# A change to a kernel

A Trainium2 kernel in Tile. Each change is traced through the code before it is run; then its result is given, and at the end why.

## The inputs

The reference program's inputs, by name, type and shape:

~~~text
x: float32 [16, 112, 256]
ctx_1024: float32 [16, 375, 256]
L0_xattn_Wq: float32 [256, 256]
L0_xattn_bq: float32 [256]
L0_xattn_Wk: float32 [256, 256]
L0_xattn_bk: float32 [256]
L0_xattn_Wv: float32 [256, 256]
L0_xattn_bv: float32 [256]
L0_ffn_w_router: float32 [256, 8]
L0_ffn_w_gating: float32 [256, 8]
L0_ffn_w_gate: float32 [8, 256, 1024]
L0_ffn_w_up: float32 [8, 256, 1024]
L0_ffn_w_down: float32 [8, 1024, 256]
~~~

## The kernel

This version passes the check below. Parts that the changes do not touch are left out, as marked.

~~~python
from contextlib import ExitStack
import concourse.bass as bass
import concourse.tile as tile
from concourse import mybir
from concourse.masks import make_identity
from concourse._compat import with_exitstack
F32 = mybir.dt.float32
FR = mybir.dt.float32r
AF = mybir.ActivationFunctionType
ALU = mybir.AluOpType
ET = mybir.EngineType
AX = mybir.AxisListType
PSUM = bass.MemoryType.PSUM
X_A11, X_A12, X_A22, X_S1, X_S2, X_S3, X_S4 = range(7)
W_B11, W_B22, W_B21, W_T1, W_T2, W_T3, W_T4 = range(7)
PROD = {
    1: (X_A11, W_B11),
    2: (X_A12, W_B21),
    3: (X_S4, W_B22),
    4: (X_A22, W_T4),
    5: (X_S1, W_T1),
    6: (X_S2, W_T2),
    7: (X_S3, W_T3),
}
class Line:
    LAG = {"PE": 0.2, "SP": 0.1}
    SECOND = 0.5
    def __init__(self, rings):
        self.ops = []
        self.writers = {}
        self.uses = {}
        self.rings = rings
        self.made = {r: [] for r in rings}
        self.home = {}
    def op(self, eng, cost, pri, emit, reads=(), writes=(), new=(), waits=(), kb=0, port=False):
        n = len(self.ops)
        if not isinstance(eng, tuple):
            eng, cost, go = (eng,), (cost,), emit
            emit = lambda e: go()
# ... lines 40 to 51 left out
    def run(self):
        ops = self.ops
        end, on, free = {}, {}, {}
        left = set(range(len(ops)))
        line = []
        wire = 2.0
        def gone(k):
            u = self.uses[k]
            return max(end[i] for i in u) if all(i in end for i in u) else None
        def room(ring, tag, now):
            r = self.rings[ring]
            made = self.made[ring]
            if isinstance(r, int):
                if len(made) < r:
                    return 0.0, len(made)
                t = gone(made[-r])
                return (None, None) if t is None else (t, len(made))
            best = (None, None)
            for name in r if tag is None else (tag if isinstance(tag, tuple) else (tag,)):
                last = [k for k in made if self.home[k] == name]
                t = gone(last[-1]) if last else 0.0
                if t is not None and (best[0] is None or max(t, now) <= best[0]):
                    best = (max(t, now), name)
            return best
        while left:
            ready = {}
            for n in left:
                engs, costs, pri, emit, deps, new, kb, port = ops[n]
                if any(d not in end for d in deps):
                    continue
                for e, cost in zip(engs, costs):
                    t = max(
                        (end[d] + (0.0 if on[d] == e else self.LAG.get(on[d], 0.1)) for d in deps), default=0.0
                    )
                    homes = {}
                    for ring, key, *tag in new:
                        r, home = room(ring, tag[0] if tag else None, max(t, free.get(e, 0.0)) - 0.1)
                        if r is None:
                            t = None
                            break
                        t = max(t, r + 0.1 if r else r)
                        homes[key] = home
                    if t is not None:
                        if port:
                            t = max(t, free.get("port", 0.0))
                        if e != engs[0]:
                            t += self.SECOND
                        ready.setdefault(e, []).append((t, pri, n, homes, cost))
            best = None
            for e, c in ready.items():
                at = max(free.get(e, 0.0), min(x[0] for x in c))
                x = min((x for x in c if x[0] <= at + 0.02), key=lambda x: (x[1], x[2]))
                if best is None or at < best[0]:
                    best = (at, e, x)
# ... lines 106 to 142 left out
):
    nc = tc.nc
    P = 128
    B, TQ, D = x.shape
    TK = cx.shape[1]
    E, _, FF = w_gate.shape
    KC = D // P
    NJ = FF // (2 * P)
    NT = B * TQ
    KT = 125
    NK = TK // KT
    G = 4
    GT = G * TQ
    NH = 2
    HT = NT // NH
    HB = B // NH
    N = HT // 2
    NTT = HT // P
    SCALE = 1.0 / 16.0
    EPS = 1e-5
    out_f = out.rearrange("b t d -> (b t) d")
    cpool = ctx.enter_context(tc.tile_pool(name="const", bufs=1))
    fpool = ctx.enter_context(tc.tile_pool(name="ffn", bufs=2))
    spool = ctx.enter_context(tc.tile_pool(name="small", bufs=3))
    pspool = ctx.enter_context(tc.tile_pool(name="ps", bufs=1, space=PSUM))
    ctx.enter_context(tc.manual_schedule(engines={ET.PE, ET.DVE, ET.Activation, ET.Pool}))
    V, GP = nc.vector, nc.gpsimd
    PASSES = ((0, 0), (0, 1), (1, 0))
    def f(t):
        return t.bitcast(F32)
    def psum(tag, name):
        return pspool.tile([P, 512], F32, tag=tag, name=name)
    def shaped(t, shape):
        n = 1
        for d in shape[1:]:
            n *= d
        v = t[: shape[0], :n]
        return v.rearrange("p (a b) -> p a b", a=shape[1]) if len(shape) == 3 else v
    BUFS = {"w": 8, "d": 4, "hhi": 4, "hlo": 4, "s": 11, "v1": 2, "raw": 3, "rawd": 2, "tt": 2, "y": 3}
    AHEAD = {"w": 32, "d": 16, "hhi": 48, "hlo": 32}
    def buf(tag, shape, name, dtype=F32):
        if tag in AHEAD:
            fpool.tile([P, AHEAD.pop(tag)], F32, tag=f"ahead_{tag}", name=f"ahead_{tag}", bufs=1)
        return fpool.tile(shape, dtype, tag=tag, name=name, bufs=BUFS[tag])
# ... lines 187 to 189 left out
    ident = cpool.tile([P, P], F32, name="ident")
    make_identity(nc, ident)
    nhalf = cpool.tile([P, G], F32, name="nhalf")
    nc.vector.memset(nhalf, -0.5)
    warm = cpool.tile([P, G], F32, name="warm")
    ones = cpool.tile([1, P], F32, name="ones")
    nc.vector.memset(ones, 1.0)
    xs_hi = [[cpool.tile([P, N], FR, name=f"xs_hi{h}{i}") for i in range(7)] for h in range(NH)]
    xs_lo = [[cpool.tile([P, N], FR, name=f"xs_lo{h}{i}") for i in range(7)] for h in range(NH)]
    pairs = [(h, b, min(2, NTT - 2 * b)) for h in range(NH) for b in range((NTT + 1) // 2)]
    accs = {(h, b): cpool.tile([P, n, D], F32, name=f"acc{h}{b}") for h, b, n in pairs}
    acc = [accs[h, b][:, i, :] for h, b, n in pairs for i in range(n)]
    cw = cpool.tile([P, NT // P, E], F32, name="cw")
    r_sb = cpool.tile([P, KC], F32, name="r_sb")
    bqk_b = cpool.tile([P, 1], F32, name="bqk_b")
    wr = cpool.tile([P, KC, 2 * E], F32, name="wr")
    WF = 2 * 7 * P
# ... lines 207 to 224 left out
    b_b = buf("rawd", [P, 2, D], "b_b")
    wv = buf("rawd", [P, KC, D], "wv")
    junk = acc[-1]
    bkb = buf("y", [P, D], "bkb").rearrange("p (k q) -> p k q", k=KC)
    def blocks_of_x(h, c0, c1):
        return [x1T[h][:, k, s * N + c0 : s * N + c1] for s in range(2) for k in range(KC)]
    def sum_x(h, i, c0=0, c1=N):
        a11, a12, a21, a22 = blocks_of_x(h, c0, c1)
        s1, s2, s3, s4 = (sx[:, k, c0:c1] for k in range(4))
        o, u, v, op = {
            X_S1: (s1, a21, a22, ALU.add), X_S2: (s2, s1, a11, ALU.subtract),
            X_S3: (s3, a11, a21, ALU.subtract), X_S4: (s4, a12, s2, ALU.subtract),
        }[i]
        nc.vector.tensor_tensor(o, u, v, op=op)
    def block_x(h, i, c0, c1):
        a11, a12, a21, a22 = blocks_of_x(h, c0, c1)
        blocks = {X_A11: a11, X_A12: a12, X_A22: a22}
        return blocks[i] if i in blocks else sx[:, i - X_S1, c0:c1]
    def split_hi(h, i, c0=0, c1=N):
        nc.scalar.copy(xs_hi[h][i][:, c0:c1], block_x(h, i, c0, c1))
    def split_lo(h, i, c0=0, c1=N):
        nc.gpsimd.tensor_sub(xs_lo[h][i][:, c0:c1], block_x(h, i, c0, c1), f(xs_hi[h][i][:, c0:c1]))
    steps = [(e, h, j, m) for e in range(E) for h in range(NH) for j in range(NJ) for m in range(2)]
    PER = 2 * NJ
    NW = E * PER
    wts = {}
    wds = {}
    raws = {}
    rawds = {}
    tts = {}
    def load_raw(k):
        e, i = divmod(k, PER)
        j, m = divmod(i, 2)
        fs = slice(2 * j * P, (2 * j + 2) * P)
        raw = buf("raw", [P, 4, P], f"raw{k}")
        nc.sync.dma_start(
            raw.rearrange("p (k s) f -> p k (s f)", k=KC),
            (w_gate, w_up)[m][e, :, fs].rearrange("(k p) f -> p k f", p=P),
        )
        raws[k] = raw
    def load_rawd(q):
        e, j = divmod(q, NJ)
        fs = slice(2 * j * P, (2 * j + 2) * P)
        rawds[q] = buf("rawd", [P, 2, D], f"rawd{q}")
        nc.sync.dma_start(rawds[q], w_down[e, fs, :].rearrange("(s p) d -> p s d", p=P))
    def load_t(k):
        b12, b11, b22, b21 = (raws[k][:, i, :] for i in range(4))
        tt = buf("tt", [P, 4, P], f"tt{k}")
        t1, t2, t3, t4 = (tt[:, i, :] for i in range(4))
        nc.gpsimd.tensor_sub(t1, b12, b11)
        nc.gpsimd.tensor_sub(t3, b22, b12)
        nc.gpsimd.tensor_sub(t2, b22, t1)
        nc.gpsimd.tensor_sub(t4, b21, t2)
        tts[k] = tt
    def wparts(k):
        return ((slice(0, 3), raws[k][:, 1:4]), (slice(3, 7), tts[k]))
    def load_hi(k, part):
        if k not in wts:
            t = buf("w", [P, 2, 7, P], f"w{k}", FR)
            wts[k] = (t[:, 0], t[:, 1])
        d, w = wparts(k)[part]
        nc.scalar.copy(wts[k][0][:, d], w)
    def load_lo(k, *parts):
        for part in parts or (0, 1):
            d, w = wparts(k)[part]
            nc.gpsimd.tensor_sub(wts[k][1][:, d], w, f(wts[k][0][:, d]))
    def load_d(q, *parts):
        for part in parts or (0, 1):
            if part == 0:
                t = buf("d", [P, 2, 2, D], f"wd{q}", FR)
                wds[q] = (t[:, 0], t[:, 1])
                nc.scalar.copy(t[:, 0], rawds[q])
            else:
                nc.gpsimd.tensor_sub(wds[q][1], rawds[q], f(wds[q][0]))
    todo = {}
    def plan(n, what, k):
        todo.setdefault((n, what), []).append(k)
    EARLY = 3
    for k in range(NW):
        e, i = divmod(k, PER)
        if e == 0:
            if i < EARLY:
                continue
            n = i - 2
            if i > EARLY:
                plan(n - 2, "raw", k)
        else:
            n = 2 * PER * (e - 1) + PER + (2, 4, 6, 7, 8, 10, 12, 13)[i]
            plan(n - 2, "raw", k)
        if k > EARLY:
            plan(n - 1, "t", k)
        plan(n, "hi", k)
        plan(n + 1, "lo", k)
    for q in range(E * NJ):
        e, j = divmod(q, NJ)
        if q == 0:
            continue
        n = 2 * j + 1 if e == 0 else 2 * PER * (e - 1) + PER + 2 * j + 7
        plan(n - 3, "rawd", q)
        plan(n, "d", q)
    def due(n, what, *more):
        for k in todo.pop((n, what), ()):
            {"raw": load_raw, "rawd": load_rawd, "t": load_t, "lo": load_lo, "d": load_d,
             "hi": load_hi}[what](k, *more)
    downs = []
    banks = {}
    done = {}
    def down_group():
        n, h, q, fi, t, hs, first, last = downs.pop(0)
        e = q // NJ
        if (h, e) not in banks:
            banks[(h, e)] = {}
        bk_ = banks[(h, e)]
        opening = t // 2 not in bk_
        if opening:
            gather(t // 2)
            bk_[t // 2] = psum(f"D{t // 2}", f"pd{h}_{e}_{t // 2}")
        pd = bk_[t // 2][:, (t % 2) * D : (t % 2 + 1) * D]
        for s, (a, w) in enumerate(PASSES):
            nc.tensor.matmul(
                pd, hs[a][:, t * P : (t + 1) * P], wds[q][w][:, fi, :],
                start=(opening and s == 0), stop=(last and s == 2), skip_group_check=True,
            )
        if last:
            done.setdefault(t // 2, []).append((h, e, t, pd))
    def gather(bank):
        if len(done.get(bank, ())) < min(2, NTT - 2 * bank):
            return
        for h, e, t, pd in done.pop(bank):
            tt = h * NTT + t
            nc.vector.scalar_tensor_tensor(
                acc[tt], pd, cw[:, tt, e : e + 1], acc[tt], op0=ALU.mult, op1=ALU.add
            )
        if e == E - 1:
            t0 = (h * NTT + 2 * bank) * P
            a = accs[h, bank]
            nc.sync.dma_start(
                out_f[t0 : t0 + a.shape[1] * P, :].rearrange("(t p) d -> p t d", p=P), a
            )
    def prod(n, ps, i, start, stop):
        e, h, j, m = steps[n]
        w_ = wts[e * PER + 2 * j + m]
        xi, wi = PROD[i]
        for s, (w, a) in enumerate(PASSES):
            nc.tensor.matmul(
                ps, w_[w][:, wi, :], (xs_hi, xs_lo)[a][h][xi],
                start=(start and s == 0), stop=(stop and s == 2), skip_group_check=True,
            )
    KEEP = 7
    def unwritten(d):
        n, _, _, fi, t = d[:5]
        halves = ((0,), (0, 1), (1,))[(t > 2) + (t > 3)]
        return n == newest[0] and any(f"hlo{T}{1 - fi}" in carry for T in halves)
    newest = [None]
    owed = [0]
    def fill(k, old_only=False):
        owed[0] += k
        while owed[0] and len(downs) > KEEP and not unwritten(downs[0]) and not (
            old_only and downs[0][0] == newest[0]
        ):
            down_group()
            owed[0] -= 1
        if len(downs) <= KEEP:
            owed[0] = 0
    sg = {}
    def tmp(tag, n):
        return buf(tag, [P, N], f"{tag}_{n}")
    def silu(n, blk, src, own=True):
        s = src if own else tmp("s", f"{n}s{blk[0]}")
        nc.scalar.activation(s, src, AF.Silu)
        sg[blk] = s
    carry = {}
    def finish(*names):
        for name in names:
            if name in carry:
                carry.pop(name)()
    def parts(hid, blk):
        T, F = blk
        return [t[:, T * N : (T + 1) * N] for t in hid[F]]
    def keep_hidden(hid, blk):
        hi, lo = parts(hid, blk)
        s = sg[blk]
        nc.scalar.copy(hi, s)
        carry["hlo%d%d" % blk] = lambda: nc.vector.tensor_sub(lo, s, f(hi))
    waiting = []
    def offer(n=1):
        while n and waiting:
            try:
                next(waiting[0])
                n -= 1
            except StopIteration:
                waiting.pop(0)
    def begin(n):
        for what in ("lo", "raw", "rawd", "t"):
            due(n, what)
        hi_now = todo.pop((n, "hi"), ())
        def hi(part):
            for k in hi_now:
                load_hi(k, part)
        hid = None
        if n % 2:
            hid = [
                (buf("hhi", [P, HT], f"hhi{n}_{F}", FR), buf("hlo", [P, HT], f"hlo{n}_{F}", FR)) for F in range(2)
            ]
        return hi, hid
    def leave(hid, blk):
        hi, lo = parts(hid, blk)
        s = sg[blk]
        carry["hhi%d%d" % blk] = lambda: nc.scalar.copy(hi, s)
        carry["hlo%d%d" % blk] = lambda: nc.vector.tensor_sub(lo, s, f(hi))
    def hide(blk, src):
        nc.vector.tensor_mul(sg[blk], sg[blk], src)
    def second_step():
        n = 1
        hi, hid = begin(n)
        pb, pc, pe = (psum(t, f"p{t}{n}")[:, :N] for t in "BCE")
        pa = e0["pa1"]
        offer()
        finish("silu01")
        prod(n, pb, 6, True, True)
        w16 = tmp("s", f"{n}w")
        nc.vector.tensor_add(w16, e0["v11"], pb)
        newest[0] = n
        offer()
        hi(0)
        prod(n, pc, 5, True, False)
        prod(n, pa, 2, False, True)
        hi(1)
        due(n, "d")
        prod(n, pe, 7, True, True)
        u3 = tmp("s", f"{n}u")
        nc.vector.tensor_add(u3, w16, pe)
        c22 = tmp("s", f"{n}c22")
        nc.vector.tensor_add(c22, u3, pc)
        prod(n, pb, 4, True, True)
        nc.vector.tensor_add(u3, u3, pb)
        hide((0, 0), pa)
        offer(2)
        keep_hidden(hid, (0, 0))
        prod(n, pc, 3, False, True)
        nc.vector.tensor_add(w16, w16, pc)
        hide((1, 1), c22)
        leave(hid, (1, 1))
        offer(2)
        hide((1, 0), u3)
        leave(hid, (1, 0))
        hide((0, 1), w16)
        leave(hid, (0, 1))
        queue_downs(n, hid)
    def step(n):
        e, h, j, m = steps[n]
        up = m == 1
        hi, hid = begin(n)
        pb, pc, pe = (psum(t, f"p{t}{n}")[:, :N] for t in "BCE")
        pa = psum("A", f"pA{n}")[:, :N]
        if up:
            gather(2)
            gather(3)
        offer()
        prod(n, pa, 1, True, False)
        nc.scalar.copy(pb, pa)
        offer()
        prod(n, pc, 5, True, False)
        p5 = tmp("v1", f"{n}p5")
        nc.scalar.copy(p5, pc)
        if up:
            newest[0] = n
        else:
            if n > 2:
                finish("hhi11", "hlo00", "hlo01")
            gather(0)
        fill(2, not up)
        prod(n, pb, 6, False, True)
        nc.scalar.copy(pe, pb)
        w16 = tmp("v1", f"{n}w")
        nc.vector.tensor_copy(w16, pb)
        if n == 2:
            hi(0)
        finish("hhi01", "hhi11", "hhi10")
        if n > 2:
            hi(0)
        offer()
        prod(n, pa, 2, False, True)
        if up:
            hide((0, 0), pa)
            hi(1)
            due(n, "d")
        else:
            silu(n, (0, 0), pa, False)
            hi(1)
        prod(n, pc, 3, False, True)
        c12 = tmp("s", f"{n}c12")
        nc.vector.tensor_add(c12, w16, pc)
        offer()
        fill(1, not up)
        prod(n, pe, 7, False, False)
        if up:
            keep_hidden(hid, (0, 0))
        else:
            silu(n, (0, 1), c12)
        c22 = tmp("s", f"{n}c22")
        nc.vector.tensor_add(c22, p5, pe)
        offer()
        if up:
            hide((0, 1), c12)
            keep_hidden(hid, (0, 1))
        else:
            finish("hlo00", "hlo01", "hlo11", "hlo10")
        fill(4, not up)
        if not up:
            gather(1)
        prod(n, pe, 4, False, True)
        if up:
            hide((1, 1), c22)
            leave(hid, (1, 1))
            hide((1, 0), pe)
            leave(hid, (1, 0))
            queue_downs(n, hid)
        else:
            silu(n, (1, 1), c22)
            silu(n, (1, 0), pe, False)
        offer()
    def queue_downs(n, hid):
        e, h, j, m = steps[n]
        order = [(0, t) for t in range(3)] + [(1, t) for t in range(NTT)] + [(0, t) for t in range(3, NTT)]
        seen = set()
        for F, t in order:
            last = j == NJ - 1 and t in seen
            seen.add(t)
            downs.append((n, h, e * NJ + j, 1 - F, t, hid[F], j == 0, last))
    BANKS = ("A", "B", "C", "E", "D0", "D1", "D2", "D3")
    line = Line({
        "bank": BANKS, "xg": 3, "ctx": 11, "xnT0": 1, "xnT1": 1, "qk0": 2, "qk1": 2, "ctT": 6, "p": 2,
        "pT": 3, "aT": 2, "x1": 3, "x1n": 2, "tt": 2, "raw": 3,
    })
    op = line.op
    banks_of = {}
    def copy_on(e, out, src):
        if e == "ACT":
            nc.scalar.copy(out, src)
        else:
            nc.vector.tensor_copy(out, src)
    EITHER = ("ACT", "DVE")
    def bank(key, shape):
        if key not in banks_of:
            name = "_".join(str(x) for x in key)
            banks_of[key] = psum(line.home[key], f"ps_{name}")
        return shaped(banks_of[key], shape)
    def own(bufs, key):
        return bufs[line.home[key] % len(bufs)]
    def many(name, *shape):
        return cpool.tile([P, *shape], F32, name=name)
    stx, mvx = many("stx", B, nc.vector.BN_STATS_DIM), many("mvx", B, nc.vector.BN_AGGR_DIM)
    st1, mv1 = many("st1", B, nc.vector.BN_STATS_DIM), many("mv1", B, nc.vector.BN_AGGR_DIM)
    rsx, nmx, rs1, nm1, cs = (many(n, B) for n in ("rsx", "nmx", "rs1", "nm1", "cs"))
    low, total = (many(n, B) for n in ("low", "total"))
    def load(pri, kb, emit, key, new=(), queue="SP"):
        op(queue, 0.45, pri, emit, writes=(key,), new=new, kb=kb)
    def row(queue, t, v):
        queue.dma_start(t[:1], v.rearrange("(o d) -> o d", o=1))
    def weight(queue, t, w):
        queue.dma_start(t, w.rearrange("(c p) d -> p c d", p=P))
    def load_router():
        nc.sync.dma_start(wr[:, :, :E], w_router.rearrange("(c p) e -> p c e", p=P))
        nc.sync.dma_start(wr[:, :, E:], w_gating.rearrange("(c p) e -> p c e", p=P))
    def load_x(g):
        nc.sync.dma_start(own(xg_b, ("xg", g)), x[g * G : (g + 1) * G].rearrange("b t d -> t b d"))
    def load_ctx(b):
        t = own(ctx_b, ("ctx", b))
        src = cx[b].rearrange("(p c) d -> p c d", c=NK)
        nc.sync.dma_start(t[:TQ], src[:TQ])
        nc.sync.dma_start(t[TQ:], src[TQ:])
    def load_x0(i):
        t = own(xg_b, ("xg", 0))
        nc.sync.dma_start(t[:, i : i + 2, :], x[i : i + 2].rearrange("b t d -> t b d"))
    def x_loaded(g):
        if g:
            op("SP", 0.45, 4 * g - 6, lambda: load_x(g), new=(("xg", ("xg", g)),), kb=448)
            return
        op("SP", 0.45, -22, lambda: load_x0(0), writes=("x0",), new=(("xg", ("xg", 0)),), kb=224)
        op("SP", 0.45, -22, lambda: load_x0(2), writes=(("xg", 0),), kb=224)
    def ctx_loaded(b):
        op("SP", 0.85, b - 3.5, lambda: load_ctx(b), new=(("ctx", ("ctx", b)),), kb=375)
    WARM = 7
    def idle():
        t = psum("A", "idle")
        for _ in range(WARM):
            nc.tensor.matmul(t, zero[:, :P], zero, start=True, stop=True)
    op("PE", 0.43 * WARM + 1.2, -50, idle)
    x_loaded(0)
    load(-19, 256, lambda: weight(nc.scalar, wn[:, 0], Wq), "wn0", queue="ACT")
    load(-18, 256, lambda: weight(nc.sync, wn[:, 1], Wk), "wn1")
    load(-17, 1, lambda: row(nc.scalar, b_b[:, 0], bq), "bq0", queue="ACT")
    load(-17, 1, lambda: row(nc.scalar, b_b[:, 1], bk), "bk0", queue="ACT")
    load(-17, 1, lambda: row(nc.scalar, bv_b, bv), "bv0", queue="ACT")
    op("ACT", 1.5, -16, lambda: nc.scalar.activation(warm, nhalf, AF.Exp), writes=("exp",))
    ctx_loaded(0)
    ctx_loaded(1)
    load(-1.9, 256, lambda: weight(nc.sync, wv, Wv), "wv")
    load(1.0, 16, load_router, "wr")
    for b in range(2, B):
        ctx_loaded(b)
    for g in range(1, B // G):
        x_loaded(g)
    def spread(name, t, pri):
        k = ("b", name)
        op("PE", 0.45, pri, lambda: nc.tensor.matmul(bank(k, [P, D]), ones, t[:1], start=True, stop=True),
           reads=(name + "0",), new=(("bank", k),))
        op("ACT", 0.38, pri, lambda: nc.scalar.copy(t, bank(k, [P, D])), reads=(k,), writes=(name,))
    spread("bk", b_b[:, 1], -15)
    spread("bq", b_b[:, 0], -14)
    spread("bv", bv_b, -13)
    def turn_bias():
        for j in range(KC):
            nc.tensor.transpose(bank(("bkb",), [P, D])[:, j * P : (j + 1) * P], b_b[:, 1, j * P : (j + 1) * P], ident)
    op("PE", 0.22, -12, turn_bias, reads=("bk",), new=(("bank", ("bkb",)),))
    op("ACT", 0.38, -5, lambda: nc.scalar.copy(bkb.rearrange("p k q -> p (k q)"), bank(("bkb",), [P, D])),
       reads=(("bkb",),), writes=("bkb",))
    def turned(s, j):
        k = ("w", s, j)
        def turn():
            for i in range(KC):
                nc.tensor.transpose(
                    bank(k, [P, D])[:, i * P : (i + 1) * P], wn[:, s, i, j * P : (j + 1) * P], ident
                )
        op("PE", 0.22, -10, turn, reads=(f"wn{s}",), new=(("bank", k),))
        op("ACT", 0.31, -10, lambda: nc.scalar.copy(wT[:, s, j, :], bank(k, [P, D])),
           reads=(k,), writes=(("wT", s, j),))
    def joined(i):
        k = ("m", i)
        def join():
            for j in range(KC):
                nc.tensor.matmul(
                    bank(k, [P, D]), wT[:, 0, j, i * P : (i + 1) * P], wT[:, 1, j, :],
                    start=(j == 0), stop=(j == KC - 1),
                )
        op("PE", 0.87, -9, join, reads=[("wT", s, j) for s in range(2) for j in range(KC)],
           new=(("bank", k),))
        op("ACT", 0.37, -9,
           lambda: nc.scalar.activation(m_sb[:, i, :], bank(k, [P, D]), AF.Copy, scale=SCALE),
           reads=(k,), writes=("m",))
    def dotted(u, v, out, key, *reads):
        def dot():
            nc.vector.tensor_tensor_reduce(
                out=junk, in0=u, in1=v, scale=SCALE, scalar=0.0, op0=ALU.mult, op1=ALU.add,
                accum_out=out,
            )
        op("DVE", 0.52, -4, dot, reads=reads, writes=(key,), port=True)
    def key_bias():
        for j in range(KC):
            nc.tensor.matmul(
                bank(("vb",), [P, D]), bkb[:, j, :], wT[:, 0, j, :],
                start=(j == 0), stop=(j == KC - 1),
            )
# ... lines 679 to 692 left out
    def group(g):
# ... lines 694 to 696 left out
        def stats(i):
            b = g * G + i
            nc.vector.bn_stats(stx[:TQ, b, :], xt()[:, i, :])
            nc.vector.bn_aggr(mvx[:TQ, b, :], stx[:TQ, b, :])
        for part in ((0, 1), (2, 3)) if g == 0 else (range(G),):
# ... lines 702 to 706 left out
            op("DVE", 0.18, pri,
               lambda of=of: nc.vector.tensor_scalar_add(rsx[:TQ, of], mvx[:TQ, of, 1], EPS),
               reads=(("st", *k),), writes=(("va", *k),))
            op("POOL", 0.55 + 0.165 * (len(part) - 1), pri,
               lambda of=of, n=len(part): nc.gpsimd.tensor_tensor(
                   rsx[:TQ, of], rsx[:TQ, of], nhalf[:TQ, :n], op=ALU.pow),
               reads=(("va", *k),), writes=(("rs", *k),))
# ... lines 714 to 717 left out
        def norm(i):
            if i % 2 == 0:
                xn_t[g, i // 2] = buf("tt", [TQ, 2, D], f"xn{g}_{i}")
            b = g * G + i
            if g == 0 and i % 2:
                nc.vector.tensor_scalar(
                    xn_t[g, i // 2][:, i % 2, :], xt()[:, i, :], mvx[:TQ, b, 0:1], rsx[:TQ, b : b + 1],
# ... lines 725 to 731 left out
        for i in range(G):
            key = ("xn", g, i // 2)
            by_dve = g == 0 and i % 2
            reads = [("nm", g, i), "x0" if g == 0 and i < 2 else ("xg", g)]
            if i % 2:
                reads.append(("xno", g, i // 2))
# ... lines 738 to 748 left out
        def turn(k):
            for i in range(G):
                nc.tensor.transpose(
                    bank(("xT", g, k), [P, GT])[:, i * TQ : (i + 1) * TQ],
                    xn_t[g, i // 2][:, i % 2, k * P : (k + 1) * P], ident[:TQ, :TQ],
                )
# ... lines 755 to 759 left out
        def project(m):
            for k in range(KC):
                nc.tensor.matmul(
                    bank(("qk", g, m, 0), [P, GT]), m_sb[:, k, m * P : (m + 1) * P], xnT_b[k],
                    start=(k == 0), stop=(k == KC - 1),
                )
# ... lines 766 to 773 left out
        def bias(i):
            b = g * G + i
            nc.vector.tensor_tensor_reduce(
                out=junk[:TQ], in0=xn_t[g, i // 2][:, i % 2, :], in1=v_b[:TQ], scale=1.0, scalar=0.0,
                op0=ALU.mult, op1=ALU.add, accum_out=cs[:TQ, b : b + 1],
            )
# ... lines 780 to 785 left out
    def batch(b):
        g, i = divmod(b, G)
        some = (BANKS[4:],) if b >= B - 2 else ()
        col = slice(b, b + 1)
        ct = lambda: own(ctx_b, ("ctx", b))
# ... lines 791 to 796 left out
        def turn(k):
            for c in range(NK):
                nc.tensor.transpose(
                    bank(("cT", b, k), [P, TK])[:, c * KT : (c + 1) * KT],
                    ct()[:, c, k * P : (k + 1) * P], ident[:KT, :KT],
                )
# ... lines 803 to 806 left out
        def score():
            for k in range(KC):
                nc.tensor.matmul(
                    bank(("sc", b), [TQ, TK]), own(qk_b[k], ("qk", g, k))[:, i * TQ : (i + 1) * TQ], ctT(k),
                    start=(k == 0), stop=(k == KC - 1),
                )
        op("PE", 1.33, b, score, reads=(("ctT", b, 0), ("ctT", b, 1), ("qk", g, 0), ("qk", g, 1)),
           new=(("bank", ("sc", b), *some),))
        op("DVE", 0.57, b,
           lambda: nc.vector.reduce_max(top(), bank(("sc", b), [TQ, TK]), axis=AX.X, negate=True),
# ... lines 817 to 825 left out
        def turn_p():
            for c in range(NK):
                nc.tensor.transpose(
                    bank(("pp", b), [KT, NK, TQ])[:, c, :], p()[:, c * KT : (c + 1) * KT], ident[:TQ, :TQ]
                )
        op("PE", 0.33, b, turn_p, reads=(("p", b),), new=(("bank", ("pp", b), *some),))
        op(EITHER, (0.45, 0.48), b, lambda e: copy_on(e, pT(), bank(("pp", b), [KT, NK, TQ])),
           reads=(("pp", b),), new=(("pT", ("pT", b)),))
        op("DVE", 0.16, b, lambda: nc.vector.reciprocal(total[:TQ, col], total[:TQ, col]),
           reads=(("p", b),), writes=(("rl", b),))
        def mix_ctx():
            for k in range(KC):
                for c in range(NK):
                    nc.tensor.matmul(
                        bank(("aa", b), [P, KC, TQ])[:, k, :], ct()[:, c, k * P : (k + 1) * P], pT()[:, c, :],
                        start=(c == 0), stop=(c == NK - 1),
                    )
        op("PE", 1.35, b, mix_ctx, reads=(("pT", b), ("ctx", b)), new=(("bank", ("aa", b), *some),))
        op(EITHER, (0.36, 0.4), b, lambda e: copy_on(e, aT()[:, 0], bank(("aa", b), [P, KC, TQ])),
           reads=(("aa", b),), new=(("aT", ("aT", b)),))
# ... lines 846 to 848 left out
        def project():
            for k in range(KC):
                for s, (a, w) in enumerate(PASSES):
                    nc.tensor.matmul(
                        bank(("po", b), [TQ, D]), aT()[:, a, k, :], (wv_hi, wv_lo)[w][:, k, :],
                        start=(k == 0 and s == 0), stop=(k == KC - 1 and s == 2),
                    )
        op("PE", 0.75, b, project, reads=(("aT", b), ("aTl", b), "wvb"), new=(("bank", ("po", b), *some),))
        op("DVE", 0.5, b,
           lambda: nc.vector.scalar_tensor_tensor(
# ... lines 859 to 861 left out
        def keep():
            t0 = b * TQ
            while t0 < (b + 1) * TQ:
                tt, p0 = divmod(t0, P)
                n = min(P - p0, (b + 1) * TQ - t0)
                nc.sync.dma_start(acc[tt][p0 : p0 + n, :], x1()[t0 - b * TQ : t0 - b * TQ + n, :])
                t0 += n
        op("SP", 0.9, b - 10, keep, reads=(("x1", b),), kb=112)
        def stats():
            nc.vector.bn_stats(st1[:TQ, b, :], x1())
            nc.vector.bn_aggr(mv1[:TQ, b, :], st1[:TQ, b, :])
            nc.vector.tensor_scalar_add(rs1[:TQ, col], mv1[:TQ, b, 1:2], EPS)
            nc.vector.tensor_scalar_mul(nm1[:TQ, col], mv1[:TQ, b, 0:1], -1.0)
# ... lines 875 to 879 left out
        def norm():
            t[0] = buf("y", [TQ, D], f"x1n{b}")
            nc.scalar.activation(
                t[0], x1(), AF.Identity, bias=nm1[:TQ, col], scale=rs1[:TQ, col]
            )
# ... lines 885 to 888 left out
        def turn_x1():
            for k in range(KC):
                nc.tensor.transpose(
                    bank(("xx", b), [P, KC, TQ])[:, k, :], t[0][:, k * P : (k + 1) * P], ident[:TQ, :TQ]
                )
        op("PE", 0.21, b, turn_x1, reads=(("x1n", b),), new=(("bank", ("xx", b), *some),))
        h, at = divmod(b, HB)
        op(EITHER, (0.36, 0.4), b,
# ... lines 897 to 903 left out
    lgs = [spool.tile([P, NTT, 2, E], F32, tag=f"lg{h}", name=f"lg{h}", bufs=1) for h in range(NH)]
    lmx = spool.tile([P, NTT, 2], F32, tag="lmx", name="lmx", bufs=1)
    lpr = spool.tile([P, NTT, E], F32, tag="lpr", name="lpr", bufs=1)
    lps = spool.tile([P, NTT], F32, tag="lps", name="lps", bufs=1)
    def route(h):
# ... lines 909 to 911 left out
        def logits(j):
            for k in range(KC):
                nc.tensor.matmul(
                    bank(key, [P, NTT, 2 * E])[:, j, :], x1T[h][:, k, j * P : (j + 1) * P], wr[:, k, :],
                    start=(k == 0), stop=(k == KC - 1),
                )
        for j in range(NTT):
            b0, b1 = j * P // TQ, (j * P + P - 1) // TQ
            op("PE", 0.46, pri, lambda j=j: logits(j),
               reads=["wr"] + [("x1T", h * HB + b) for b in range(b0, b1 + 1)] + ([key] if j else []),
               writes=((key,) if j else ()), new=(() if j else (("bank", key, *((BANKS[4:],) if h else ())),)))
        op("ACT", 0.26, pri,
           lambda: nc.scalar.copy(lg, bank(key, [P, NTT, 2 * E]).rearrange("p j (s e) -> p j s e", s=2)),
           reads=(key,), writes=(("l", h),))
        def shift():
            nc.vector.reduce_max(lmx, lg, axis=AX.X)
            nc.vector.tensor_sub(lg, lg, lmx.unsqueeze(3).to_broadcast([P, NTT, 2, E]))
        op("DVE", 0.9, pri, shift, reads=[("l", h)] + ([("cw", 0)] if h else []), writes=(("ls", h),))
        def exps():
            nc.scalar.activation(lg[:, :, 0, :], lg[:, :, 0, :], AF.Exp)
            nc.scalar.activation(lg[:, :, 1, :], lg[:, :, 1, :], AF.Exp, scale=10.0)
        op("ACT", 0.5, pri, exps, reads=(("ls", h),), writes=(("le", h), "exp"))
        def sums():
            nc.vector.reduce_sum(lmx, lg, axis=AX.X)
            nc.vector.reciprocal(lmx, lmx)
        def shares():
            nc.vector.tensor_mul(lg, lg, lmx.unsqueeze(3).to_broadcast([P, NTT, 2, E]))
            nc.vector.tensor_mul(lpr, lg[:, :, 0, :], lg[:, :, 1, :])
        def rest():
            nc.vector.reduce_sum(lps, lpr, axis=AX.X)
            nc.vector.tensor_scalar_add(lps, lps, 1e-9)
            nc.vector.reciprocal(lps, lps)
        def weights():
            nc.vector.tensor_mul(
                cw[:, h * NTT : (h + 1) * NTT, :], lpr, lps.unsqueeze(2).to_broadcast([P, NTT, E])
            )
        if h:
            tail.extend((sums, shares, rest, weights))
            return
        op("DVE", 0.5, pri + 12, sums, reads=(("le", h),), writes=(("w1", h),))
        op("DVE", 0.55, pri + 12, shares, reads=(("w1", h),), writes=(("w2", h),))
        op("DVE", 0.6, pri + 12, rest, reads=(("w2", h),), writes=(("w3", h),))
        op("DVE", 0.3, pri + 12, weights, reads=(("w3", h),), writes=(("cw", h),))
    def split(h, i, pri, *reads):
        op("ACT", 0.57, pri, lambda: split_hi(h, i), reads=reads, writes=(("xh", h, i),))
        op("POOL", 1.12, pri, lambda: split_lo(h, i), reads=(("xh", h, i),) + reads, writes=(("xs", h, i),))
    early = lambda h: [("x1T", h * HB + b) for b in range(HB // 2)]
    late = lambda h: [("x1T", h * HB + b) for b in range(HB // 2, HB)]
    route(0)
    for h in range(NH):
        for i in (X_A11, X_A12):
            split(h, i, (6.5, 28)[h], *early(h))
    for n, i in enumerate((X_S1, X_S2, X_S3, X_S4)):
        op("DVE", 0.63, 9.5 + 0.1 * n, lambda i=i: sum_x(0, i),
           reads=early(0) + late(0) + [("sx", k) for k in (X_S1, X_S2, X_S3, X_S4)[:n]], writes=(("sx", i),),
           port=True)
    for i in (X_S2, X_S1, X_S3, X_A22, X_S4):
        split(0, i, 10.5, *late(0), *([("sx", i)] if i != X_A22 else []))
    route(1)
    M = N // 2
    there = [("x1T", HB + b) for b in (0, 1, HB // 2, HB // 2 + 1)]
    SUMS = (X_S1, X_S2, X_S3, X_S4)
    for n, i in enumerate(SUMS):
        op("DVE", 0.36, 29 + 0.1 * n, lambda i=i: sum_x(1, i, 0, M),
           reads=there + [("sx1", k) for k in SUMS[:n]] + [("xs", 0, k) for k in SUMS], writes=(("sx1", i),),
           port=True)
    for i in (X_A22, X_S1, X_S2, X_S3, X_S4):
        of = there + ([("sx1", i)] if i != X_A22 else [])
        op("ACT", 0.37, 29, lambda i=i: split_hi(1, i, 0, M), reads=of, writes=(("xh1", i),))
        op("POOL", 0.62, 29, lambda i=i: split_lo(1, i, 0, M), reads=[("xh1", i)] + of, writes=(("xs1", i),))
    PLACES = {
        0: [("xg", 1), ("ctx", 9)], 1: [("xg", 2), ("ctx", 10)], 2: [("x1T", b) for b in range(HB)],
    }
    raw_of = {}
    for k in range(EARLY):
        pri = 11 + k
        op("SP", 0.45, pri - 3, lambda k=k: load_raw(k), new=(("raw", ("raw", k)),), kb=256)
        op("POOL", 1.9, pri, lambda k=k: load_t(k), reads=(("raw", k), ("xnd", B // G - 1)), new=(("tt", ("t", k)),))
        for part in range(2):
            op("ACT", (0.52, 0.63)[part], pri, lambda k=k, part=part: load_hi(k, part),
               reads=(("raw", k), ("t", k)) + ((("wh", k - 1 + part),) if k + part else ()), writes=(("wh", k),),
               waits=PLACES[k])
        for part in range(2):
            op("POOL", (1.02, 1.31)[part], pri, lambda k=k, part=part: load_lo(k, part),
               reads=(("wh", k), ("raw", k), ("t", k)), writes=(("w", k),))
    op("SP", 0.45, 11, lambda: load_raw(EARLY), new=(("raw", ("raw", EARLY)),), kb=256)
    op("POOL", 1.9, 29.5, lambda: load_t(EARLY), reads=(("raw", EARLY),), new=(("tt", ("t", EARLY)),))
    op("SP", 0.45, 9, lambda: load_rawd(0), writes=("rawd",), waits=("bq", "bk"), kb=256)
    op("ACT", 0.63, 13.5, lambda: load_d(0, 0), reads=("rawd",), writes=("d0h",), waits=("wn0", "wn1"))
    op("POOL", 1.3, 13.5, lambda: load_d(0, 1), reads=("rawd", "d0h"), writes=("d0",))
    e0 = {}
    def first(tag, i, start, stop):
        if tag not in e0:
            e0[tag] = bank(("first", tag), [P, N])
        prod(0, e0[tag], i, start, stop)
    def P1(tag, i, start, stop, reads=(), fresh=False):
        key = ("first", tag)
        xi = PROD[i][0]
        op("PE", 0.61, 30, lambda: first(tag, i, start, stop),
           reads=(("xs", 0, xi), ("w", 0)) + tuple(reads) + (() if fresh else (key,)),
           writes=(() if fresh else (key,)), new=((("bank", key, tag),) if fresh else ()))
    tail_s = [("ctT", b, k) for b in range(B - 3, B) for k in range(KC)]
    def v1_():
        e0["v1"] = tmp("v1", 0)
        nc.scalar.copy(e0["v1"], e0["A"])
    def add(out, u, v, *reads, waits=()):
        def go():
            if out not in e0:
                e0[out] = tmp("s", f"0{out}")
            nc.vector.tensor_add(e0[out], e0[u], e0[v])
        op("DVE", 0.63, 30, go, reads=reads, writes=((out, len(reads), v),), waits=waits)
        return (out, len(reads), v)
    P1("A", 1, True, False, fresh=True)
    op("ACT", 0.54, 30, v1_, reads=(("first", "A"),), writes=("v1",),
       waits=[("aT", B - 2), ("aTl", B - 2)])
    P1("B", 6, True, True, fresh=True)
    w16 = add("w", "v1", "B", "v1", ("first", "B"), waits=tail_s)
    P1("C", 5, True, False, fresh=True)
    P1("A", 2, False, True, reads=("v1",))
    def silu0():
        silu(0, (0, 0), e0["A"], False)
    op("ACT", 1.9, 30, silu0, reads=(("first", "A"), "exp", w16), writes=("silu0",))
    P1("E", 7, True, True, fresh=True)
    u3 = add("u", "w", "E", w16, ("first", "E"))
    c22 = add("c22", "u", "C", u3, ("first", "C"))
    P1("B", 4, True, True, reads=(w16,))
    c21 = add("c21", "u", "B", u3, ("first", "B"), c22)
    P1("C", 3, False, True, reads=(c22,))
    c12 = add("c12", "w", "C", u3, c21, ("first", "C"), c22)
    op("ACT", 0.58, 30, lambda: silu(0, (1, 1), e0["c22"]), reads=(c22, c21, "silu0"), writes=("silu11",))
    op("ACT", 0.58, 30, lambda: silu(0, (1, 0), e0["c21"]), reads=(c21, "silu11"), writes=("silu10",))
    def second():
        e0["pa1"] = bank(("second",), [P, N])
        prod(1, e0["pa1"], 1, True, False)
    def v1_second():
        e0["v11"] = tmp("v1", 1)
        nc.scalar.copy(e0["v11"], e0["pa1"])
    op("PE", 0.61, 31, second, reads=(("w", 1), ("xs", 0, X_A11)), new=(("bank", ("second",), BANKS[4:]),))
    line.uses["second",].append(None)
    op("ACT", 0.54, 31, v1_second, reads=(("second",), "v1"), writes=("v11",), waits=[("aT", B - 1), ("aTl", B - 1)])
    line.run()
    carry["silu01"] = lambda: silu(0, (0, 1), e0["c12"])
    for what in ("raw", "rawd"):
        due(0, what)
    def later(what, *blocks):
        return lambda: [what(1, i, M, N) for i in blocks]
    REST = {
        3: [later(sum_x, X_S1, X_S2), later(split_hi, X_A22, X_S1), later(split_lo, X_A22), later(sum_x, X_S3),
            later(split_hi, X_S2), later(sum_x, X_S4)],
        4: [later(split_lo, X_S1), later(split_hi, X_S3), later(split_lo, X_S2), later(split_hi, X_S4),
            later(split_lo, X_S3), later(split_lo, X_S4)],
        7: tail[:1], 8: tail[1:2], 9: tail[2:3], 10: tail[3:],
    }
    def parts_of(pieces):
        for piece in pieces:
            piece()
            yield
    for n in range(1, len(steps)):
        if n in REST:
            waiting.append(parts_of(REST[n]))
        step(n) if n > 1 else second_step()
        offer()
        assert not waiting
    KEEP = 0
    finish("hhi11", "hhi10", "hlo00", "hlo01", "hlo11", "hlo10")
    while downs:
        down_group()
        for bank_ in range(4):
            gather(bank_)
    assert not todo, todo
_INS = [
    "x", "ctx_1024", "L0_xattn_Wq", "L0_xattn_bq", "L0_xattn_Wk", "L0_xattn_bk", "L0_xattn_Wv",
    "L0_xattn_bv", "L0_ffn_w_router", "L0_ffn_w_gating", "L0_ffn_w_gate", "L0_ffn_w_up",
    "L0_ffn_w_down",
]
_OUTS = [((16, 112, 256), "float32")]
def kernel(**inputs):
    import numpy as _np
    import concourse.bacc as _bacc
    import concourse.tile as _tile
    from concourse import mybir as _mybir
    from concourse.bass_utils import run_bass_kernel_spmd as _run
    nc = _bacc.Bacc("TRN2", target_bir_lowering=False, num_devices=1)
    arrays, args = {}, []
    for name in _INS:
        a = _np.ascontiguousarray(inputs[name])
        arrays[f"in_{name}_dram"] = a
        args.append(
            nc.dram_tensor(
                f"in_{name}_dram", a.shape, _mybir.dt.from_np(a.dtype), kind="ExternalInput"
            ).ap()
        )
    for i, (shape, dtype) in enumerate(_OUTS):
        dt = _mybir.dt.from_np(_np.dtype(dtype))
        args.append(nc.dram_tensor(f"out_{i}_dram", shape, dt, kind="ExternalOutput").ap())
    with _tile.TileContext(nc) as tc:
        kernel_body(tc, *args)
    r = _run(nc, [arrays], core_ids=[0])
    got = tuple(r.results[0][f"out_{i}_dram"] for i in range(len(_OUTS)))
    return got[0]
~~~

## The check

Each version is built for the chip and then run in the instruction-level simulator with its race detector on. The run must end, and the outputs must be finite and agree with the reference within bounds. A version can fail by a data race, a semaphore race, a deadlock, NaN or inf, wrong values, a read of memory that it has not written, or a refusal by the build. The simulator fills memory that was never written with NaN and refuses most reads of bytes that still belong to an earlier tile. Tile gives a tile its slot at its first write; tiles of one tag take their slots in the order in which the code first writes them, while other ready work may be reordered; a deadlock over slots is found when the kernel is built. The race detector takes semaphore waits and drains, with what follows from them, as order. Queue order serves between TensorE's matmuls and transposes, except in the row-tile case below; on another engine it does not order a compute instruction's write after an earlier compute instruction's read, whatever the distance. It also counts as data races, when nothing orders them, two engines on one PSUM bank and 32-partition quadrant, reads included; two matmuls from different row tiles of one tiling mode into one bank and quadrant; and two Pool instructions in which different Q7 cores both read or both write the same 16 partitions, the cores being counted from each operand's start partition. A wait on an engine's compute instruction covers its earlier compute instructions. Most reads of SBUF or PSUM bytes last written under another tensor's name are refused, padding included.

## Change 1, to the kernel above

~~~diff
--- before.py
+++ after.py
@@ -347,15 +347,18 @@
             )
         if last:
             done.setdefault(t // 2, []).append((h, e, t, pd))
-    def gather(bank):
-        if len(done.get(bank, ())) < min(2, NTT - 2 * bank):
+    added = {}
+    def gather(bank, some=False):
+        size = min(2, NTT - 2 * bank)
+        if len(done.get(bank, ())) < (1 if some else size):
             return
         for h, e, t, pd in done.pop(bank):
             tt = h * NTT + t
             nc.vector.scalar_tensor_tensor(
                 acc[tt], pd, cw[:, tt, e : e + 1], acc[tt], op0=ALU.mult, op1=ALU.add
             )
-        if e == E - 1:
+            added[h, bank, e] = added.get((h, bank, e), 0) + 1
+        if e == E - 1 and added[h, bank, e] == size:
             t0 = (h * NTT + 2 * bank) * P
             a = accs[h, bank]
             nc.sync.dma_start(
@@ -475,8 +478,7 @@
         e, h, j, m = steps[n]
         up = m == 1
         hi, hid = begin(n)
-        pb, pc, pe = (psum(t, f"p{t}{n}")[:, :N] for t in "BCE")
-        pa = psum("A", f"pA{n}")[:, :N]
+        pa, pb, pc = (psum(t, f"p{t}{n}")[:, :N] for t in "ABC")
         if up:
             gather(2)
             gather(3)
@@ -487,14 +489,15 @@
         prod(n, pc, 5, True, False)
         p5 = tmp("v1", f"{n}p5")
         nc.scalar.copy(p5, pc)
+        finish("fourth")
         if up:
             newest[0] = n
         else:
             if n > 2:
                 finish("hhi11", "hlo00", "hlo01")
             gather(0)
-        fill(2, not up)
         prod(n, pb, 6, False, True)
+        pe = psum("E", f"pE{n}")[:, :N]
         nc.scalar.copy(pe, pb)
         w16 = tmp("v1", f"{n}w")
         nc.vector.tensor_copy(w16, pb)
@@ -516,7 +519,6 @@
         c12 = tmp("s", f"{n}c12")
         nc.vector.tensor_add(c12, w16, pc)
         offer()
-        fill(1, not up)
         prod(n, pe, 7, False, False)
         if up:
             keep_hidden(hid, (0, 0))
@@ -528,25 +530,30 @@
         if up:
             hide((0, 1), c12)
             keep_hidden(hid, (0, 1))
+            hide((1, 1), c22)
+            leave(hid, (1, 1))
         else:
             finish("hlo00", "hlo01", "hlo11", "hlo10")
-        fill(4, not up)
-        if not up:
-            gather(1)
-        prod(n, pe, 4, False, True)
+            silu(n, (1, 1), c22)
+        fill(7, not up)
         if up:
-            hide((1, 1), c22)
-            leave(hid, (1, 1))
-            hide((1, 0), pe)
-            leave(hid, (1, 0))
             queue_downs(n, hid)
         else:
-            silu(n, (1, 1), c22)
-            silu(n, (1, 0), pe, False)
+            gather(1)
         offer()
+        def fourth():
+            prod(n, pe, 4, False, True)
+            if up:
+                hide((1, 0), pe)
+                leave(hid, (1, 0))
+            else:
+                silu(n, (1, 0), pe, False)
+        carry["fourth"] = fourth
     def queue_downs(n, hid):
         e, h, j, m = steps[n]
         order = [(0, t) for t in range(3)] + [(1, t) for t in range(NTT)] + [(0, t) for t in range(3, NTT)]
+        if n == len(steps) - 1:
+            order = [(F, t) for t in range(NTT) for F in range(2)]
         seen = set()
         for F, t in order:
             last = j == NJ - 1 and t in seen
@@ -1073,11 +1080,13 @@
         offer()
         assert not waiting
     KEEP = 0
-    finish("hhi11", "hhi10", "hlo00", "hlo01", "hlo11", "hlo10")
+    for _ in range(3):
+        down_group()
+    finish("fourth", "hhi11", "hhi10", "hlo00", "hlo01", "hlo11", "hlo10")
     while downs:
         down_group()
         for bank_ in range(4):
-            gather(bank_)
+            gather(bank_, True)
     assert not todo, todo
 _INS = [
     "x", "ctx_1024", "L0_xattn_Wq", "L0_xattn_bq", "L0_xattn_Wk", "L0_xattn_bk", "L0_xattn_Wv",
~~~

### Trace

**Step 1. The hunks.**
- `gather` gains `some` and a counter `added[h, bank, e]`. It touches D0..D3, `acc`, and the output DMA.
- `step` creates `pa, pb, pc` at the top. `pe` (tag E) is created after product 6.
- `finish("fourth")` runs after the `p5` copy. `fill(2)` and `fill(1)` go, and `fill(4)` becomes `fill(7)`.
- `hide((1, 1))` and `silu (1,1)` move before the fill. Product 4 and its reader become the closure `fourth`, kept in `carry`.
- `queue_downs` orders the last step by `t`, with both F together.
- The tail runs three groups, then `fourth` and the other finishes, then groups with `gather(bank_, True)`.

**Step 2. Bank E across steps.** Can `nc.scalar.copy(pe, pb)` of step n overwrite bank E while step n-1 still needs it? The order in step n is product 1 to A, copy to B, product 5 to C, `p5`, then `finish("fourth")`, which issues product 4 into pE(n-1) and its reader (DVE `hide` or ACT `silu`). Then come product 6, `pe = psum("E", ...)` and the copy. All uses of pE(n-1) precede the first write of pE(n), so the one slot is released by earlier instructions, with no cycle. At n=2 there is no "fourth" in `carry`, and `second_step` uses its own E tile completely. At the last step the tail's `finish("fourth", ...)` drains it. This closes.

**Step 3. Accumulation in E.** Products 7 and 4 have start False over data that ScalarE wrote. The Trainium skill says ScalarE writes leave the written bits alone and a matmul adds where the bit is set. E received 448 columns from `P1("E", 7, True, True)` and again from `second_step`; no later start=True matmul hits bank E. NT=1792, HT=896, N=448, so the columns match. Downs with start=True go to the D banks only. `c22 = p5 + pe` is emitted before product 4, so it reads the sum without it, as intended; the later write to the same tile is a tracked write after read.

**Step 4. `sg` and the closures.** Is `sg[(1, 0)]` right when read? Even step n: `fourth` runs in n+1 and sets `sg[(1,0)]`. Odd step n+1: its `fourth` runs in n+2 and multiplies that entry; the next setting is in n+3. `n`, `hid`, `pe` and `up` are locals of each call. `hide((1, 1), c22)` uses the entry set by the even step before its `fill(7)`, and `c22` is added above it.

`leave(hid, (1, 0))` puts hhi10 and hlo10 into `carry` during `finish("fourth")`. The same even step then runs `finish("hhi01", "hhi11", "hhi10")` and later the four hlo names. In the tail, "fourth" is first in the tuple, and `finish` tests each name in turn, so hhi10 and hlo10 are found. hi01 is written directly by `keep_hidden`. Both complete.

**Step 5. Slots of "s" (11) and "v1" (2).** Step 0 makes six s tiles, step 1 three; then an even step makes s0, c12, c22, and the odd one s1 (inside `fourth`), c12, c22: six a pair. Numbered, step 2 holds 9, 10, 11 and step 3 begins with 12. Tile 11 needs one free slot; tile 0 (`w`) is last read in c12. Tile 12 needs another, and tile 1's latest possible use is the hlo finish in step 2, before step 3. In steady state the tile eleven back is nearly two pairs back: when c22 at 6(p+1)+2 is made, s1 of pair p-1 is finished, since its hlo10 ran in step 2p. In "v1", p5(n-1) is last read by c22 of n-1; `w16` likewise by c12. No wait points forward.

**Step 6. Weight slots.** `fourth` reads w(n-1) one step later; can a new w tile claim that slot first? The tuple of eight gives PER=8 and NJ=4. Expert 1 loads hi in steps 10, 12, 14, 15, 16, 18, 20, 21; the replaced w(i) is last read by `fourth` in step 9+i: 9, 10, 11, 12, 13, 14, 15, 16. The tightest is i=0, with 9 before 10. Each following expert shifts both by 16. In one step, `hi(0)` and `hi(1)` come after `finish("fourth")` anyway. This closes.

**Step 7. The down queue.** NTT=7 gives 14 groups per odd step. Step 1 queues 14. Step 2: `old_only` and `downs[0][0] == newest[0]` stop it, with owed 7. Step 3: newest=3, seven run, KEEP=7 stops, owed resets, 14 join: 21. Step 4 runs the seven of step 1, step 5 seven of step 3, step 6 the other seven. Does a group run before its hidden block (1,0) exists? Groups of step 3 start in step 5; its `fourth`, hhi10 and hlo10 ran in step 4. Hidden slots (4, two per odd step): step 7 reuses those of step 3, last read in step 6. wd(4) loads in step 15, while wd(0) of step 9's groups ends in step 12; wd(7) loads in 21 against 18. All hold.

**Step 8. The tail.** After the last step L, 7 groups of L-2 and 14 of L remain. The first three run on L-2, whose hidden was finished in L-1. Then the finishes write all of L's blocks. L's order `(0,0), (1,0), (0,1)...` marks `last` on the second F of each t, since `t in seen`. Bank openings happened at j=0, so start is False here and nothing is cleared.

**Step 9. Partial gathers.** With t=0 done, DVE reads `pd` columns 0..255 of D0 while PE goes on to t=1 in columns 256..511 of the same bank. The Trainium skill warns that disjoint columns in one bank and quadrant still collide. Both are slices of the one tile `bk_[t // 2]`, and Tile orders two engines' accesses to the same bank within a tensor, so the read and the next matmul are semaphore-ordered. Queue order is not relied on.

The counter reaches 1, then 2 for banks 0..2, and 1 for bank 3 whose size is 1, so each output DMA goes once after both adds and covers both rows of `accs`. In ordinary calls the pop holds `size` entries, so the DMA still fires. Could `done[bank]` mix two (h, e)? The opening group gathers a full bank first; no.

**Step 10. Remaining places.** `step` keeps its six `offer` calls plus one in the loop: seven for REST's six pieces and the StopIteration, so `assert not waiting` holds. The tail weights `cw` for h=1 come by step 10, before h=1's first gather after step 15. Parts of batch, group and route are left out, but no hunk touches them.

**Step 11. Weighing.** No fault was found. The riskiest new access is the half-bank DVE read beside the next matmul, closed by both being slices of one `pd` tile; next is the delayed product 4, closed by `finish("fourth")` standing before `pe = psum("E", ...)`. The forecast is a pass.

Verdict before the run: it passes the check (chance of passing: 88 in 100).

### Result

The version passed the check.

## Why change 1 passed

A near version read memory that it had not written, or went out of bounds:

~~~text
RuntimeError: Attempt to read data for sbuf tensor hlo127_0_10953 (id: 1272) accessed memory that's potentially conflicting with
  - hlo123_1_10678 (line 186, id: 1246)
~~~

From that version to this one:

~~~diff
--- before.py
+++ after.py
@@ -533,10 +533,11 @@
             hide((1, 1), c22)
             leave(hid, (1, 1))
-            queue_downs(n, hid)
         else:
             finish("hlo00", "hlo01", "hlo11", "hlo10")
             silu(n, (1, 1), c22)
         fill(7, not up)
-        if not up:
+        if up:
+            queue_downs(n, hid)
+        else:
             gather(1)
         offer()
~~~

The tail is where it could most easily have broken. `for _ in range(3): down_group()` stands before the `finish` that runs the `hlo` closures, and it bypasses the `unwritten` guard of `fill`. It is safe only if the first three queued groups belong to step 125.

In this version step 2 leaves owed at 7. Step 3 calls `fill(7, not up)` on 14 groups, stops at `KEEP = 7`, and `owed[0] = 0` clears the debt; `queue_downs` then makes 21. Each later step runs seven, so 7 of step 125 and 14 of step 127 reach the tail.

The near version queued first. Step 3 then has 28 groups and 14 owed, runs all 14 of step 1 and stops above `KEEP`. Step 4 finds only the newest groups, is blocked by `old_only`, and owes seven again. This repeats to step 127, so only its own 14 groups remain. The first, F=0 and t=0, reads the low half of `hid[0]`, which is `hlo127_0`; its `hlo00` closure is still in `carry`. The message names exactly that tensor, over bytes of `hlo123_1`.

The deciding rule, that a read needs an earlier write under that tensor's name, is the check's; the counts come from the code. The near version on a chip: not run.

The trace in hindsight. The forecast was right. Steps 7 and 8 decided it: step 7 carried the seven owed from step 2 into the `KEEP` reset of step 3, and step 8 counted 7 groups of L-2 and 14 of L at the tail, so the three early groups have their hidden blocks written. Step 11 named the half-bank read as the riskiest access, whereas the near version broke at the early tail groups that step 8 had closed. Step 10 left batch, group and route aside as unchanged. The result settles for the simulator the doubts over bank E, the partial gathers and the weight slots; it settles nothing about a chip.

To carry over. When a queue with a keep limit and a carried debt is filled before rather than after it is drained, recount its contents through the first trips to the last, and check that any unguarded drain at the tail still meets only entries whose operands are written.
